# A change to a kernel

A Trainium2 kernel in Tile. Each change is traced through the code before it is run; then its result is given, and at the end why.

## The inputs

From the reference program:

~~~python
kernel_name = 'mk_seq_preln_d1_jaxref_r4_762ed8'
~~~

The reference program's inputs, by name, type and shape:

~~~text
L0_attn_x: float32 [8, 512, 256]
L0_attn_fWin: float32 [256, 1160]
L0_attn_fconvw: float32 [4, 1, 640]
L0_attn_fconvb: float32 [640]
L0_attn_fdtb: float32 [8]
L0_attn_fAlog: float32 [8]
L0_attn_fD: float32 [8]
L0_attn_fnormw: float32 [512]
L0_attn_fWout: float32 [512, 256]
L0_attn_bWin: float32 [256, 1160]
L0_attn_bconvw: float32 [4, 1, 640]
L0_attn_bconvb: float32 [640]
L0_attn_bdtb: float32 [8]
L0_attn_bAlog: float32 [8]
L0_attn_bD: float32 [8]
L0_attn_bnormw: float32 [512]
L0_attn_bWout: float32 [512, 256]
L0_attn_Wo: float32 [512, 256]
L0_attn_bo: float32 [256]
L0_ffn_W: float32 [256, 256]
L0_ffn_b: float32 [256]
L0_ffn_V_r: float32 [256, 32]
L0_ffn_C: float32 [256, 32]
~~~

## The kernel

This version passes the check below. Parts that the changes do not touch are left out, as marked.

~~~python
from contextlib import ExitStack
import concourse.bass as bass
import concourse.tile as tile
from concourse import mybir
from concourse.masks import make_identity
from concourse._compat import with_exitstack
F32 = mybir.dt.float32
AF = mybir.ActivationFunctionType
ALU = mybir.AluOpType
PSUM = bass.MemoryType.PSUM
DRAM = bass.MemoryType.DRAM
P = 128
NB, L, DM = 8, 512, 256
NC = L // P
DI = 512
NS = 64
NH, HD = 8, 64
NK = DM // P
NBLK = DI // P
DPROJ = 2 * DI + 2 * NS + NH
XBC0, DT0 = DI, 2 * DI + 2 * NS
NSG = 2
R = 32
EPS = 1e-5
LOG1P_TERMS = 9
@with_exitstack
def tile_bimamba_ffn(
    ctx: ExitStack,
    tc: tile.TileContext,
    x: bass.AP,
    win: bass.AP,
    conv: bass.AP,
    heads: bass.AP,
    normw: bass.AP,
    wout_t: bass.AP,
    wo: bass.AP,
    bo: bass.AP,
    w_t: bass.AP,
    b_ffn: bass.AP,
    v_t: bass.AP,
    c_t: bass.AP,
# ... lines 42 to 47 stand in the diff
    p_seed = ctx.enter_context(tc.tile_pool(name="p_seed", bufs=1, space=PSUM))
    p_proj = ctx.enter_context(tc.tile_pool(name="p_proj", bufs=3, space=PSUM))
    p_tr = ctx.enter_context(tc.tile_pool(name="p_tr", bufs=2, space=PSUM))
    p_y = ctx.enter_context(tc.tile_pool(name="p_y", bufs=2, space=PSUM))
    xin = ctx.enter_context(tc.tile_pool(name="xin", bufs=2))
    seqp = ctx.enter_context(tc.tile_pool(name="seq", bufs=2))
    small = ctx.enter_context(tc.tile_pool(name="small", bufs=2))
    convp = ctx.enter_context(tc.tile_pool(name="conv", bufs=2))
    chp = ctx.enter_context(tc.tile_pool(name="chunk", bufs=2))
    outp = ctx.enter_context(tc.tile_pool(name="outp", bufs=2))
    def ps(p, shape, name):
        return p.tile(shape, F32, name=name, tag=p.name)
    xt = {}
    def load(b, chunks=1):
        xt[b] = xin.tile([P, NC, DM], F32, name=f"x_{b}", tag="x")
        for c in range(0, NC, NC // chunks):
            cs = slice(c, c + NC // chunks)
            sp.dma_start(out=xt[b][:, cs], in_=x[b].rearrange("(c p) d -> p c d", p=P)[:, cs])
    win_sb = const.tile([P, 2, NK, DT0], F32, name="win_sb")
    wdt = const.tile([P, NK, 184], F32, name="wdt")
    conv_sb = const.tile([P, 2, NBLK + 1, 5], F32, name="conv_sb")
    normw_sb = const.tile([P, 2, NBLK], F32, name="normw_sb")
    bo_sb = const.tile([P, DM], F32, name="bo_sb")
    bf_sb = const.tile([P, DM], F32, name="bf_sb")
    dcol = const.tile([P, 2, NBLK], F32, name="dcol")
    dtb_col = const.tile([P, 1], F32, name="dtb_col")
    a_col = const.tile([P, 1], F32, name="a_col")
    def load_win(d, cols):
        sp.dma_start(out=win_sb[:, d, :, cols], in_=win[d].rearrange("(k p) n -> p k n", p=P)[:, :, cols])
    load(0, NC)
    for d in range(2):
        act.dma_start(out=conv_sb[:, d], in_=conv[d].rearrange("(k p) j -> p k j", p=P))
    load_win(0, slice(XBC0, DT0))
    load(1)
    load_win(1, slice(XBC0, DT0))
    pool.memset(wdt, 0.0)
    for d in range(2):
        act.dma_start(
            out=wdt[:, :, 56 + 64 * d:64 + 64 * d],
            in_=win[d].rearrange("(k p) n -> p k n", p=P)[:, :, DT0:DT0 + NH],
        )
        rows = slice(d * 64, (d + 1) * 64)
        for to, j in ((dtb_col, 0), (a_col, 1)):
            act.dma_start(
                out=to[rows, :], in_=heads[j, d].unsqueeze(0).unsqueeze(2).to_broadcast([NC * NSG, NH, 1])
            )
    for d in range(2):
        load_win(d, slice(0, XBC0))
    for d in range(2):
        sp.dma_start(out=normw_sb[:, d], in_=normw[d].rearrange("(k p) -> p k", p=P))
        for two in range(2):
            sp.dma_start(
                out=dcol[two * HD:(two + 1) * HD, d, :],
                in_=heads[2, d].rearrange("(k two) -> two k", two=2)[two:two + 1, :].to_broadcast([HD, NBLK]),
            )
# ... lines 103 to 110 stand in the diff
    pool.memset(zeros, 0.0)
    neghalf = const.tile([P, NC], F32, name="neghalf")
    pool.memset(neghalf, -0.5)
    samed = const.tile([P, P], F32, name="samed")
    pool.memset(samed, 0.0)
    pool.memset(samed[:64, :64], 1.0)
# ... lines 117 to 124 stand in the diff
        pool.memset(cbd[i], 0.0)
    wy = const.tile([P, 2, NBLK, DM], F32, name="wy")
    wf = const.tile([P, NK, DM], F32, name="wf")
    staged = {}
    def load_weights():
        for d in range(2):
            wot = chp.tile([P, NK, DI], F32, name=f"wot{d}", tag="lam", bufs=6)
            sp.dma_start(out=wot, in_=wout_t[d].rearrange("(k p) n -> p k n", p=P))
            wo_sb = chp.tile([P, NK, DM], F32, name=f"wo_sb{d}", tag="yg", bufs=12)
            sp.dma_start(out=wo_sb, in_=wo[d * DM:(d + 1) * DM].rearrange("(k p) n -> p k n", p=P))
            staged[d] = wot, wo_sb
        wt_sb = chp.tile([P, NK, DM], F32, name="wt_sb", tag="yg", bufs=12)
        sp.dma_start(out=wt_sb, in_=w_t.rearrange("(k p) n -> p k n", p=P))
        vt_sb = outp.tile([R, DM], F32, name="vt_sb", tag="xh2")
        sp.dma_start(out=vt_sb, in_=v_t)
        ct_sb = outp.tile([R, DM], F32, name="ct_sb", tag="xh2")
        sp.dma_start(out=ct_sb, in_=c_t)
        staged["ffn"] = wt_sb, vt_sb, ct_sb
        sp.dma_start(out=bo_sb, in_=bo.to_broadcast([P, DM]))
        sp.dma_start(out=bf_sb, in_=b_ffn.to_broadcast([P, DM]))
    def prepare_wy(d):
        wot, wo_sb = staged[d]
        for blk in range(NBLK):
            pw = ps(p_y, [P, DM], f"pwy_{d}_{blk}")
            for k in range(NK):
                pe.matmul(
                    pw, lhsT=wot[:, k, blk * P:(blk + 1) * P], rhs=wo_sb[:, k, :],
                    start=(k == 0), stop=(k == NK - 1),
                )
            act.activation(wy[:, d, blk, :], pw, AF.Copy, scale=normw_sb[:, d, blk:blk + 1])
    def prepare_wf():
        wt_sb, vt_sb, ct_sb = staged["ffn"]
        for k in range(NK):
# ... lines 158 to 169 stand in the diff
        nm = small.tile([P, n], F32, name=f"{name}_nm", tag=f"lnnm{n}")
        pool.tensor_scalar(rs, mv[:, :, 1], 1.0, EPS, ALU.mult, ALU.add)
        pool.tensor_tensor(rs, rs, neghalf[:, :n], ALU.pow)
        pool.tensor_tensor(nm, mv[:, :, 0], rs, ALU.mult)
# ... lines 174 to 188 stand in the diff
        pt = ps(p_tr, [P, L], f"pxh_{b}_{k}")
        for c in range(NC):
            pe.transpose(pt[:, c * P:(c + 1) * P], xt[b][:, c, k * P:(k + 1) * P], ident)
        act.copy(seq[b]["xhT"][:, k, :], pt)
        if k == NK - 1:
            xt.pop(b)
# ... lines 195 to 249 stand in the diff
        pt = ps(p_tr, [P, 2, P], f"pdw_{b0}")
        pe.transpose(pt[:, 0, :], dt, ident)
        pe.transpose(pt[:, 1, :], wl, ident)
        g["dw"] = sm("dw", b0, (P, 2, P), bufs=2)
        act.copy(g["dw"], pt)
        last = sm("last", b0, (P, 64))
        act.activation(last[F], fold[F], AF.Copy, scale=dec[F, P - 1:P])
        act.activation(last[W], fold[W], AF.Copy, scale=dec[W, 0:1])
        pt = ps(p_tr, [P, NC, NSG * NH], f"ptot_{b0}")
        pe.matmul(pt.rearrange("p c j -> p (c j)"), lhsT=samed, rhs=last, start=True, stop=True)
        g["tot"] = sm("tot", b0, (P, NC, NSG * NH), bufs=2)
        act.copy(g["tot"][F], pt[F])
        act.copy(g["tot"][W], pt[W, ::-1, :])
    class Block:
        def __init__(self, b, d, blk):
            self.b, self.d, self.blk, self.s = b, d, blk, seq[b]
        def project(self):
            b, d, blk, s = self.b, self.d, self.blk, self.s
            if ("xc", d) not in s and blk < NBLK:
                s["xc", d] = seqp.tile([P, NBLK, L], F32, name=f"xc_{b}_{d}", tag="xc", bufs=4)
            c0 = XBC0 + blk * P
            pp = self.pp = ps(p_proj, [P, L], f"pp_{b}_{d}_{blk}")
            for k in range(NK):
                pe.matmul(
                    pp, lhsT=win_sb[:, d, k, c0:c0 + P], rhs=s["xhT"][:, k, :],
                    start=(k == 0), stop=(k == NK - 1),
                )
            if blk == NBLK:
# ... lines 278 to 285 stand in the diff
                if self.d:
                    to, of = of, to
                dve.scalar_tensor_tensor(
                    self.acc[:, to], self.pp[:, of], self.w[:, 3 - j:4 - j], self.acc[:, to],
                    ALU.mult, ALU.add,
                )
        def silu(self):
            b, d, s = self.b, self.d, self.s
            if self.blk < NBLK:
                act.activation(self.acc, self.acc, AF.Silu)
                return
            if "bb" not in s:
                s["bb"] = seqp.tile([P, NC, P], F32, name=f"bb_{b}", tag="bb")
                s["cc"] = seqp.tile([P, NC, P], F32, name=f"cc_{b}", tag="cc")
            bs, cs = slice(0, NS), slice(NS, P)
            for to, rows in ((s["bb"], bs), (cbd[b % 2][:, :, d, :], cs), (s["cc"], cs)):
                half = to[d * NS:(d + 1) * NS]
                act.activation(
                    half if d == 0 else half[:, ::-1, :],
                    self.acc[rows, :].rearrange("p (c t) -> p c t", c=NC), AF.Silu,
                )
    def tokenwise_b(b):
        s = seq[b]
        pt = ps(p_tr, [P, NC, P], f"pbn_{b}")
        for c in range(NC - 1):
            pe.transpose(pt[:, c, :], s["bb"][:, c, :], ident)
        s["bn"] = seqp.tile([P, NC - 1, P], F32, name=f"bn_{b}", tag="bn")
        act.copy(s["bn"], pt[:, :NC - 1, :])
    def hb(ap):
        return ap.rearrange("p (h e) -> p h e", h=NH)
    class Pair:
        def __init__(self, b, c):
            self.b, self.c, self.s = b, c, seq[b]
            self.cn = (c, NC - 1 - c)
            self.tcol = [slice(n * P, (n + 1) * P) for n in self.cn]
            self.name = f"{b}_{c}"
            self.r0 = [d * 64 + (n * NSG + self.s["i"]) * NH for d, n in enumerate(self.cn)]
            self.xdt, self.xw = {}, {}
        def tile(self, tag, shape, bufs=2, d=""):
            return chp.tile(list(shape), F32, name=f"{tag}_{self.name}_{d}", tag=tag, bufs=bufs)
        def fetch(m):
            m.lam = [m.tile("lam", (P, NH, P), 6, d) for d in range(2)]
            for d in range(2):
                sp.dma_start(out=m.lam[d].rearrange("p h t -> p (h t)"), in_=m.spread("dat", d, P))
        def fetch_dec(m):
            if m.c:
                m.dec = m.tile("dec", (P, NH, P))
                for d in range(2):
                    sp.dma_start(
                        out=m.dec[d * NS:(d + 1) * NS].rearrange("p h t -> p (h t)"),
                        in_=m.spread("dec", d, NS),
                    )
        def spread(m, key, d, rows):
            of = m.s["g"][key][m.r0[d]:m.r0[d] + NH, :]
            return of.rearrange("h t -> (h t)").unsqueeze(0).to_broadcast([rows, NH * P])
        def scale_c(m):
            if m.c:
                pool.tensor_tensor(
                    m.dec, m.dec, m.s["cc"][:, m.c, :].unsqueeze(1).to_broadcast([P, NH, P]), ALU.mult
                )
        def scan(m, d):
            for a in range(2):
                lam = m.lam[d].rearrange("p (a h) t -> p a (h t)", a=2)[:, a, :]
                sd = seed
                if d:
                    lam, sd = lam[:, ::-1], seed[:, ::-1]
                dve.tensor_tensor_scan(lam, lam, sd, 0.0, ALU.mult, ALU.add)
        def turn(m, d):
            pt = ps(p_tr, [P, DI], f"pxs_{m.name}_{d}")
            for blk in range(NBLK):
                pe.transpose(pt[:, blk * P:(blk + 1) * P], m.s["xc", d][:, blk, m.tcol[d]], ident)
            m.xw[d] = m.tile("xs", (P, DI), 4, d)
            act.copy(m.xw[d], pt)
        def scale_x(m, d):
            dw = m.s["g"]["dw"]
            cols = slice(m.r0[d], m.r0[d] + NH)
            m.xdt[d] = m.tile("xdt", (P, DI), 4, d)
            for j, to in ((0, m.xdt[d]), (1, m.xw[d])):
                if j == 0 or m.c < NC - 1:
                    pool.tensor_tensor(
                        hb(to), hb(m.xw[d]), dw[:, j, cols].unsqueeze(2).to_broadcast([P, NH, HD]), ALU.mult
                    )
        def cb(m):
            m.pcb = ps(p_tr, [P, 2, P], f"cb_{m.name}")
            pe.matmul(
                m.pcb.rearrange("p d t -> p (d t)"), lhsT=m.s["bb"][:, m.c, :],
                rhs=cbd[m.b % 2][:, m.c].rearrange("p d t -> p (d t)"), start=True, stop=True,
            )
        def mix(m, d):
            dve.tensor_tensor(
                m.lam[d], m.lam[d], m.pcb[:, d, :].unsqueeze(1).to_broadcast([P, NH, P]), ALU.mult
            )
        def skip(m, d):
            yg = m.s["yg", d, m.cn[d]] = m.tile("yg", (P, NBLK, P), 12, d)
            for blk in range(NBLK):
                act.activation(
                    yg[:, blk, :], m.s["xc", d][:, blk, m.tcol[d]], AF.Copy, scale=dcol[:, d, blk:blk + 1]
                )
        def gate(m, d):
            if d == 0:
                m.sz = m.tile("sz", (P, 2, NBLK, P))
            pz = ps(p_proj, [P, NBLK, P], f"pz_{m.name}_{d}")
            for blk in range(NBLK):
                for k in range(NK):
                    pe.matmul(
# ... lines 391 to 397 stand in the diff
                m.h_new = m.tile("h", (P, DI))
                pool.tensor_tensor(
                    hb(m.h_new), hb(m.s["h"]), tot.unsqueeze(2).to_broadcast([P, NH, HD]), ALU.mult
                )
        def outputs(m):
            m.py = [ps(p_y, [P, NBLK, P], f"py_{m.name}_{d}") for d in range(2)]
            def add(d, h, lhsT, rhs, first, last):
                blk, two = divmod(h, 2)
                pe.matmul(
                    m.py[d][two * HD:(two + 1) * HD, blk, :], lhsT=lhsT, rhs=rhs, start=first, stop=last,
                    skip_group_check=True,
                )
            order = [(d, 2 * blk + two) for blk in range(NBLK) for d in range(2) for two in range(2)]
            if m.c:
                for d, h in order:
                    rows = slice(d * NS, (d + 1) * NS)
                    add(d, h, m.s["h"][rows, h * HD:(h + 1) * HD], m.dec[rows, h, :], h < 2, False)
            for d in range(2):
                for h in range(NH):
                    add(d, h, m.xdt[d][:, h * HD:(h + 1) * HD], m.lam[d][:, h, :], m.c == 0 and h < 2, h >= NH - 2)
# ... lines 418 to 424 stand in the diff
            if m.c == 0:
                m.h_new = m.tile("h", (P, DI))
                act.copy(m.h_new, pst)
            else:
                dve.tensor_tensor(m.h_new, m.h_new, pst, ALU.add)
            m.s["h"] = m.h_new
# ... lines 431 to 452 stand in the diff
            self.rows = slice(c * P, (c + 1) * P)
        def load(t):
            t.x1 = outp.tile([P, 1, DM], F32, name=f"x1_{t.name}", tag="x1", bufs=4)
            sp.dma_start(out=t.x1[:, 0, :], in_=x[t.b, t.rows, :])
        def bias1(t):
            pool.tensor_tensor(t.x1[:, 0, :], t.x1[:, 0, :], bo_sb, ALU.add)
        def project(t):
            t.pm = ps(p_proj if t.b == NB - 1 else p_y, [P, 2, DM], f"pm_{t.name}")
            for d in range(2):
                yg = t.s.pop(("yg", d, t.c))
                for blk in range(NBLK):
                    pe.matmul(
                        t.pm[:, d, :], lhsT=yg[:, blk, :], rhs=wy[:, d, blk, :],
                        start=(blk == 0), stop=(blk == NBLK - 1),
                    )
        def residual(t):
            for d in range(2):
# ... lines 470 to 480 stand in the diff
            for k in range(NK):
                pe.transpose(pt[:, k, :], t.xh[:, k * P:(k + 1) * P], ident)
# ... lines 483 to 518 stand in the diff
    pairs = {i: Pair(*order[i]) for i in range(2)}
    for i in range(2):
# ... lines 521 to 540 stand in the diff
            k += m
# ... lines 542 to 560 stand in the diff
        when(begun(i - 2), "store")
        for j in range(n):
# ... lines 563 to 652 stand in the diff
    from concourse.bass_utils import run_bass_kernel_spmd
    g = {k: np.asarray(v) for k, v in inputs.items()}
    def both(name):
        return [g[f"L0_attn_f{name}"], g[f"L0_attn_b{name}"]]
    arrays = {
        "x": g["L0_attn_x"],
        "win": np.stack(both("Win")),
        "conv": np.stack(
            [np.concatenate([w[:, 0, :].T, b[:, None]], axis=1) for w, b in zip(both("convw"), both("convb"))]
        ),
        "heads": np.stack([np.stack(both(n)) for n in ("dtb", "Alog", "D")]),
        "normw": np.stack(both("normw")),
        "wout_t": np.stack([w.T for w in both("Wout")]),
        "wo": g["L0_attn_Wo"],
# ... lines 667 to 674 left out
    args = [
        nc.dram_tensor(k, v.shape, mybir.dt.from_np(v.dtype), kind="ExternalInput").ap()
        for k, v in arrays.items()
    ]
    args.append(nc.dram_tensor("out_0_dram", (NB, L, DM), F32, kind="ExternalOutput").ap())
# ... lines 680 to 683 left out
~~~

## The check

Each version is built for the chip and then run in the instruction-level simulator with its race detector on. The run must end, and the outputs must be finite and agree with the reference within bounds. A version can fail by a data race, a semaphore race, a deadlock, NaN or inf, wrong values, a read of memory that it has not written, or a refusal by the build. The simulator fills memory that was never written with NaN and refuses most reads of bytes that still belong to an earlier tile. Tile gives a tile its slot at its first write; tiles of one tag take their slots in the order in which the code first writes them, while other ready work may be reordered; a deadlock over slots is found when the kernel is built.

## Change 1, to the kernel above

~~~diff
--- before.py
+++ after.py
@@ -42,6 +42,18 @@
     out: bass.AP,
 ):
     nc = tc.nc
+    traced = nc.cur_bb.bb.instructions
+    pinned = {"upto": len(traced)}
+    def pin():
+        for i in traced[pinned["upto"]:]:
+            if i.engine in pinned:
+                tc.add_manual_dep(
+                    i, pinned[i.engine].name,
+                    mybir.DependencyInfo(mybir.DependencyClass.NoSync, mybir.DependencyReason.DATA),
+                    reason="order",
+                )
+            pinned[i.engine] = i
+        pinned["upto"] = len(traced)
     pe, dve, act, pool, sp = nc.tensor, nc.vector, nc.scalar, nc.gpsimd, nc.sync
     const = ctx.enter_context(tc.tile_pool(name="const", bufs=1))
     dram = ctx.enter_context(tc.tile_pool(name="dram", bufs=2, space=DRAM))
@@ -103,8 +115,6 @@
     ident = const.tile([P, P], F32, name="ident")
     make_identity(nc, ident)
     seed = p_seed.tile([P, NC * P], F32, name="seed")
-    for j in range(NC):
-        dve.tensor_copy(seed[:, j * P:(j + 1) * P], ident)
     ones = const.tile([P, 1], F32, name="ones")
     pool.memset(ones, 1.0)
     zeros = const.tile([P, P], F32, name="zeros")
@@ -117,8 +127,6 @@
     pool.memset(samed[64:, 64:], 1.0)
     fold = const.tile([P, 64], F32, name="fold")
     pool.tensor_tensor(fold, ident[:, :64], ident[:, 64:], ALU.add)
-    act.activation(a_col, a_col, AF.Exp)
-    dve.tensor_scalar(a_col, a_col, -1.0, None, ALU.mult)
     cbd = []
     for i in range(2):
         cbd.append(const.tile([P, NC, 2, P], F32, name=f"cbd{i}"))
@@ -158,12 +166,13 @@
             pw = ps(p_y, [P, DM], f"pwf_{k}")
             pe.matmul(pw, lhsT=vt_sb[:, k * P:(k + 1) * P], rhs=ct_sb, start=True, stop=True)
             dve.tensor_tensor(wf[:, k, :], pw, wt_sb[:, k, :], ALU.add)
-    def statistics(src, n, name):
-        st = small.tile([P, n, 6], F32, name=f"{name}_st", tag=f"st{n}")
-        mv = small.tile([P, n, 2], F32, name=f"{name}_mv", tag=f"mv{n}")
-        for c in range(n):
-            dve.bn_stats(st[:, c, :], src[:, c, :])
-            dve.bn_aggr(mv[:, c, :], st[:, c, :])
+    def statistics(src, n, name, only=None, mv=None):
+        if mv is None:
+            mv = small.tile([P, n, 2], F32, name=f"{name}_mv", tag=f"mv{n}")
+        for c in range(n) if only is None else only:
+            st = small.tile([P, 6], F32, name=f"{name}_st{c}", tag="st", bufs=4)
+            dve.bn_stats(st, src[:, c, :])
+            dve.bn_aggr(mv[:, c, :], st)
         return mv
     def scales(mv, n, name):
         rs = small.tile([P, n], F32, name=f"{name}_rs", tag=f"lnrs{n}")
@@ -174,15 +183,16 @@
         pool.tensor_scalar(nm, nm, -1.0, None, ALU.mult)
         return rs, nm
     seq = {b: {} for b in range(NB)}
-    def norm1(b, at_once=NC):
-        xh = xt[b]
-        for c0 in range(0, NC, at_once):
-            name = f"ln1_{b}_{c0}"
-            rs, nm = scales(statistics(xh[:, c0:c0 + at_once], at_once, name), at_once, name)
-            for c in range(at_once):
-                act.activation(
-                    xh[:, c0 + c, :], xh[:, c0 + c, :], AF.Identity, bias=nm[:, c:c + 1], scale=rs[:, c:c + 1]
-                )
+    def stats1(b, c0):
+        seq[b]["mv"] = statistics(xt[b], NC, f"ln1_{b}", range(c0, c0 + 2), seq[b].get("mv"))
+    def scales1(b):
+        seq[b]["rsnm"] = scales(seq[b].pop("mv"), NC, f"ln1_{b}")
+    def norm1(b):
+        rs, nm = seq[b].pop("rsnm")
+        for c in range(NC):
+            act.activation(
+                xt[b][:, c, :], xt[b][:, c, :], AF.Identity, bias=nm[:, c:c + 1], scale=rs[:, c:c + 1]
+            )
     def turn1(b, k):
         if k == 0:
             seq[b]["xhT"] = seqp.tile([P, NK, L], F32, name=f"xhT_{b}", tag="xhT", bufs=3)
@@ -195,55 +205,66 @@
     def sm(name, b0, shape=(P, P), bufs=1):
         return small.tile(list(shape), F32, name=f"{name}_{b0}", tag=name, bufs=bufs)
     F, W = slice(0, 64), slice(64, P)
-    def steps(b0):
-        pd = ps(p_tr, [P, 4, P], f"pdt_{b0}")
-        v, e, z, u = (pd[:, j, :] for j in range(4))
+    def steps_v(b0):
+        pd = ps(p_tr, [P, P], f"pdt_{b0}")
         n = 0
         for i in range(NSG):
             for c in range(NC):
                 w0 = 56 - (c * NSG + i) * NH
                 for k in range(NK):
                     pe.matmul(
-                        v, lhsT=wdt[:, k, w0:w0 + P], rhs=seq[b0 + i]["xhT"][:, k, c * P:(c + 1) * P],
+                        pd, lhsT=wdt[:, k, w0:w0 + P], rhs=seq[b0 + i]["xhT"][:, k, c * P:(c + 1) * P],
                         start=(n == 0), stop=(n == NSG * NC * NK - 1),
                     )
                     n += 1
-        r, dt, dec, wl = (sm(k, b0) for k in ("r", "dt", "dec", "wl"))
-        act.activation(v, v, AF.Identity, bias=dtb_col[:, 0:1])
-        act.activation(e, v, AF.Abs)
-        act.activation(e, e, AF.Exp, scale=-1.0)
-        dve.tensor_scalar(z, e, 2.0, None, ALU.add)
-        dve.reciprocal(r, z)
-        dve.tensor_tensor(z, e, r, ALU.mult)
-        act.activation(u, z, AF.Square)
-        dve.tensor_scalar(v, v, 0.0, None, ALU.max)
-        pol = r
-        dve.tensor_scalar(pol, u, 1.0 / (2 * LOG1P_TERMS - 1), None, ALU.mult)
-        for j in range(LOG1P_TERMS - 2, 0, -1):
-            dve.scalar_tensor_tensor(pol, pol, 1.0 / (2 * j + 1), u, ALU.add, ALU.mult)
-        dve.scalar_tensor_tensor(pol, pol, 1.0, z, ALU.add, ALU.mult)
-        dve.scalar_tensor_tensor(dt, pol, 2.0, v, ALU.mult, ALU.add)
-        pda = u
-        dve.tensor_scalar(pda, dt, a_col[:, 0:1], -1e30, ALU.mult, ALU.max)
-        act.activation(pda, pda, AF.Exp)
-        da = r
-        act.copy(da, pda)
-        dve.tensor_tensor_scan(dec[F], pda[F], zeros[F], 1.0, ALU.mult, ALU.add)
-        dve.tensor_tensor_scan(dec[W, ::-1], pda[W, ::-1], zeros[W], 1.0, ALU.mult, ALU.add)
-        dve.memset(wl[F, P - 1:P], 1.0)
-        dve.memset(wl[W, 0:1], 1.0)
-        dve.tensor_tensor_scan(wl[F, P - 2::-1], pda[F, P - 1:0:-1], zeros[F, 1:], 1.0, ALU.mult, ALU.add)
-        dve.tensor_tensor_scan(wl[W, 1:], pda[W, :P - 1], zeros[W, 1:], 1.0, ALU.mult, ALU.add)
-        pool.tensor_tensor(wl, wl, dt, ALU.mult)
-        dve.memset(da[F, 0:1], 0.0)
-        dve.memset(da[W, P - 1:P], 0.0)
-        g = {"rows": (dt, wl, dec)}
-        g["dat"] = dram.tile([P, P], F32, name=f"dat_{b0}", tag="dat")
-        g["dec"] = dram.tile([P, P], F32, name=f"dec_{b0}", tag="dec")
-        sp.dma_start(out=g["dat"], in_=da)
-        sp.dma_start(out=g["dec"], in_=dec)
-        for i in range(NSG):
-            seq[b0 + i]["g"], seq[b0 + i]["i"] = g, i
+        v = sm("v", b0)
+        act.activation(v, pd, AF.Identity, bias=dtb_col[:, 0:1])
+        return v
+    class Steps:
+        def __init__(self, b0, v):
+            self.b0, self.v = b0, v
+            self.r, self.dt, self.dec, self.wl = (sm(k, b0) for k in ("r", "dt", "dec", "wl"))
+        def begin(m):
+            pzu = ps(p_tr, [P, 2, P], f"pzu_{m.b0}")
+            m.z, m.u = pzu[:, 0, :], pzu[:, 1, :]
+            act.activation(m.u, m.v, AF.Abs)
+            act.activation(m.u, m.u, AF.Exp, scale=-1.0)
+        def ratio(m):
+            dve.tensor_scalar(m.z, m.u, 2.0, None, ALU.add)
+            dve.reciprocal(m.r, m.z)
+            dve.tensor_tensor(m.z, m.u, m.r, ALU.mult)
+            act.activation(m.u, m.z, AF.Square)
+        def series(m):
+            pol, u = m.r, m.u
+            dve.tensor_scalar(pol, u, 1.0 / (2 * LOG1P_TERMS - 1), None, ALU.mult)
+            for j in range(LOG1P_TERMS - 2, 0, -1):
+                dve.scalar_tensor_tensor(pol, pol, 1.0 / (2 * j + 1), u, ALU.add, ALU.mult)
+            dve.scalar_tensor_tensor(pol, pol, 1.0, m.z, ALU.add, ALU.mult)
+            dve.tensor_scalar(u, m.v, 0.0, None, ALU.max)
+            dve.scalar_tensor_tensor(m.dt, pol, 2.0, u, ALU.mult, ALU.add)
+            dve.tensor_scalar(u, m.dt, a_col[:, 0:1], -1e30, ALU.mult, ALU.max)
+            act.activation(u, u, AF.Exp)
+            m.da = m.v
+            act.copy(m.da, u)
+        def decays(m):
+            dec, wl, da, u = m.dec, m.wl, m.da, m.u
+            dve.memset(wl[F, P - 1:P], 1.0)
+            dve.memset(wl[W, 0:1], 1.0)
+            dve.tensor_tensor_scan(wl[F, P - 2::-1], u[F, P - 1:0:-1], zeros[F, 1:], 1.0, ALU.mult, ALU.add)
+            dve.tensor_tensor_scan(wl[W, 1:], u[W, :P - 1], zeros[W, 1:], 1.0, ALU.mult, ALU.add)
+            dve.memset(da[F, 0:1], 0.0)
+            dve.memset(da[W, P - 1:P], 0.0)
+            dve.tensor_tensor_scan(dec[F], u[F], zeros[F], 1.0, ALU.mult, ALU.add)
+            dve.tensor_tensor_scan(dec[W, ::-1], u[W, ::-1], zeros[W], 1.0, ALU.mult, ALU.add)
+            g = {"rows": (m.dt, wl, dec)}
+            g["dat"] = dram.tile([P, P], F32, name=f"dat_{m.b0}", tag="dat")
+            g["dec"] = dram.tile([P, P], F32, name=f"dec_{m.b0}", tag="dec")
+            sp.dma_start(out=g["dat"], in_=da)
+            sp.dma_start(out=g["dec"], in_=dec)
+            for i in range(NSG):
+                seq[m.b0 + i]["g"], seq[m.b0 + i]["i"] = g, i
+        def weigh(m):
+            pool.tensor_tensor(m.wl, m.wl, m.dt, ALU.mult)
     def steps_by_token(b0):
         g = seq[b0]["g"]
         dt, wl, dec = g.pop("rows")
@@ -278,8 +299,9 @@
                 self.acc = convp.tile([P, L], F32, name=f"acc_{b}_{d}", tag="acc")
             else:
                 self.acc = s["xc", d][:, blk, :]
-            w = self.w = conv_sb[:, d, blk, :]
-            act.activation(self.acc, pp, AF.Identity, bias=w[:, 4:5], scale=w[:, 3:4])
+            self.w = conv_sb[:, d, blk, :]
+        def tap(self):
+            act.activation(self.acc, self.pp, AF.Identity, bias=self.w[:, 4:5], scale=self.w[:, 3:4])
         def convolve(self):
             for j in range(1, 4):
                 to, of = slice(j, L), slice(0, L - j)
@@ -391,7 +413,9 @@
                         pz[:, blk, :], lhsT=win_sb[:, d, k, blk * P:(blk + 1) * P],
                         rhs=m.s["xhT"][:, k, m.tcol[d]], start=(k == 0), stop=(k == NK - 1),
                     )
-            act.activation(m.sz[:, d], pz, AF.Silu)
+            m.pz = pz
+        def gate_silu(m, d):
+            act.activation(m.sz[:, d], m.pz, AF.Silu)
         def decay_state(m):
             if 0 < m.c < NC - 1:
                 tot = m.s["g"]["tot"][:, m.c, m.s["i"] * NH:(m.s["i"] + 1) * NH]
@@ -418,7 +442,7 @@
         def add_state(m):
             if m.c == NC - 1:
                 return
-            pst = ps(p_y, [P, DI], f"pst_{m.name}")
+            pst = ps(p_proj, [P, DI], f"pst_{m.name}")
             for d in range(2):
                 rows = slice(d * NS, (d + 1) * NS)
                 pe.matmul(pst[rows, :], lhsT=m.s["bn"][:, m.c, rows], rhs=m.xw[d], start=True, stop=True)
@@ -431,22 +455,26 @@
         def evict(m, d):
             yg = m.s["yg", d, m.cn[d]]
             dve.tensor_tensor(yg, m.py[d], yg, ALU.add)
+        def times_gate(m, d):
+            yg = m.s["yg", d, m.cn[d]]
             pool.tensor_tensor(yg, yg, m.sz[:, d], ALU.mult)
         def square(m, d):
             act.activation(m.sz[:, d], m.s["yg", d, m.cn[d]], AF.Square)
+        def norm_sum(m):
+            m.ss = ps(p_tr, [P, 2], f"ss_{m.name}")
+            for d in range(2):
+                pe.matmul(m.ss[:, d:d + 1], lhsT=m.sz[:, d, 0, :], rhs=ones, start=True, stop=True)
+        def norm_mean(m):
+            m.rs = small.tile([P, 2], F32, name=f"rms_{m.name}", tag="rms", bufs=8)
+            dve.tensor_scalar(m.rs, m.ss, 1.0 / DI, EPS, ALU.mult, ALU.add)
+        def norm_power(m):
+            pool.tensor_tensor(m.rs, m.rs, neghalf[:, :2], ALU.pow)
+            for d in range(2):
+                m.s["rs", d, m.cn[d]] = m.rs[:, d:d + 1]
         def presum(m):
             sq = m.sz
             pool.tensor_tensor(sq[:, :, :2], sq[:, :, :2], sq[:, :, 2:], ALU.add)
             pool.tensor_tensor(sq[:, :, 0], sq[:, :, 0], sq[:, :, 1], ALU.add)
-        def rms(m):
-            ss = ps(p_tr, [P, 2], f"ss_{m.name}")
-            for d in range(2):
-                pe.matmul(ss[:, d:d + 1], lhsT=m.sz[:, d, 0, :], rhs=ones, start=True, stop=True)
-            rs = small.tile([P, 2], F32, name=f"rms_{m.name}", tag="rms", bufs=8)
-            dve.tensor_scalar(rs, ss, 1.0 / DI, EPS, ALU.mult, ALU.add)
-            pool.tensor_tensor(rs, rs, neghalf[:, :2], ALU.pow)
-            for d in range(2):
-                m.s["rs", d, m.cn[d]] = rs[:, d:d + 1]
     class Tail:
         def __init__(self, b, c):
             self.b, self.c, self.s, self.name = b, c, seq[b], f"{b}_{c}"
@@ -470,11 +498,13 @@
                 dve.scalar_tensor_tensor(
                     t.x1[:, 0, :], t.pm[:, d, :], t.s["rs", d, t.c], t.x1[:, 0, :], ALU.mult, ALU.add
                 )
-            mv = statistics(t.x1, 1, f"ln2_{t.name}")
-            t.rs, t.nm = scales(mv, 1, f"ln2_{t.name}")
+            t.mv = statistics(t.x1, 1, f"ln2_{t.name}")
+        def scales(t):
+            t.rs, t.nm = scales(t.mv, 1, f"ln2_{t.name}")
         def norm2(t):
             t.xh = outp.tile([P, DM], F32, name=f"xh2_{t.name}", tag="xh2")
             act.activation(t.xh, t.x1[:, 0, :], AF.Identity, bias=t.nm, scale=t.rs)
+        def bias2(t):
             pool.tensor_tensor(t.x1[:, 0, :], t.x1[:, 0, :], bf_sb, ALU.add)
         def turn(t):
             pt = ps(p_tr, [P, NK, P], f"pxt_{t.name}")
@@ -483,36 +513,75 @@
             t.xT = outp.tile([P, NK, P], F32, name=f"xT_{t.name}", tag="xT")
             act.copy(t.xT, pt)
         def ffn(t):
-            pf = ps(p_y, [P, DM], f"pf_{t.name}")
+            t.pf = ps(p_y, [P, DM], f"pf_{t.name}")
             for k in range(NK):
-                pe.matmul(pf, lhsT=t.xT[:, k, :], rhs=wf[:, k, :], start=(k == 0), stop=(k == NK - 1))
-            dve.tensor_tensor(t.x1[:, 0, :], pf, t.x1[:, 0, :], ALU.add)
+                pe.matmul(t.pf, lhsT=t.xT[:, k, :], rhs=wf[:, k, :], start=(k == 0), stop=(k == NK - 1))
+        def add_ffn(t):
+            dve.tensor_tensor(t.x1[:, 0, :], t.pf, t.x1[:, 0, :], ALU.add)
         def store(t):
             sp.dma_start(out=out[t.b, t.rows, :], in_=t.x1[:, 0, :])
     blocks = [(d, blk) for blk in [NBLK, *range(NBLK)] for d in range(2)]
-    norm1(0, 1)
-    for k in range(NK):
-        turn1(0, k)
     first = {key: Block(0, *key) for key in blocks}
-    def whole(*keys):
-        for key in keys:
-            first[key].project()
-        for key in keys:
-            first[key].convolve()
-        for key in keys:
-            first[key].silu()
-    whole((0, NBLK), (0, 0))
+    xh = xt[0]
+    halves = []
+    for c0 in range(0, NC, 2):
+        mv = statistics(xh[:, c0:c0 + 2], 2, f"ln1_0_{c0}")
+        halves.append(scales(mv, 2, f"ln1_0_{c0}"))
+    for half, (rs, nm) in enumerate(halves):
+        c = 2 * half
+        act.activation(xh[:, c, :], xh[:, c, :], AF.Identity, bias=nm[:, 0:1], scale=rs[:, 0:1])
+        c += 1
+        dve.tensor_scalar(xh[:, c, :], xh[:, c, :], rs[:, 1:2], nm[:, 1:2], ALU.mult, ALU.add)
+    seq[0]["xhT"] = seqp.tile([P, NK, L], F32, name="xhT_0", tag="xhT", bufs=3)
+    pt = [ps(p_tr, [P, L], f"pxh_0_{k}") for k in range(NK)]
+    for c in range(NC):
+        for k in range(NK):
+            pe.transpose(pt[k][:, c * P:(c + 1) * P], xh[:, c, k * P:(k + 1) * P], ident)
+    act.copy(seq[0]["xhT"][:, 0, :], pt[0])
+    dve.tensor_copy(seq[0]["xhT"][:, 1, :], pt[1])
+    xt.pop(0)
+    for j in range(NC):
+        dve.tensor_copy(seed[:, j * P:(j + 1) * P], ident)
+    def projected(*key):
+        first[key].project()
+        first[key].tap()
+    projected(0, NBLK)
+    projected(0, 0)
+    projected(0, 1)
+    stats1(1, 0)
+    first[0, NBLK].convolve()
+    stats1(1, 2)
+    scales1(1)
     norm1(1)
     for k in range(NK):
         turn1(1, k)
-    steps(0)
-    whole((1, NBLK), (0, 1))
-    whole((1, 0), (1, 1))
+    first[0, NBLK].silu()
+    v = steps_v(0)
+    st = Steps(0, v)
+    st.begin()
+    act.activation(a_col, a_col, AF.Exp)
+    first[0, 0].convolve()
+    dve.tensor_scalar(a_col, a_col, -1.0, None, ALU.mult)
+    st.ratio()
+    first[0, 0].silu()
+    projected(1, NBLK)
+    first[0, 1].convolve()
+    st.series()
+    first[0, 1].silu()
+    projected(1, 0)
+    first[1, NBLK].convolve()
+    st.decays()
+    st.weigh()
+    first[1, NBLK].silu()
+    projected(1, 1)
     load_weights()
+    first[1, 0].convolve()
+    tokenwise_b(0)
     steps_by_token(0)
-    whole((0, 2), (1, 2))
-    tokenwise_b(0)
-    whole((0, 3), (1, 3))
+    first[1, 0].silu()
+    projected(0, 2)
+    first[1, 1].convolve()
+    first[1, 1].silu()
     load(2)
     order = [(b, c) for b in range(NB) for c in range(NC)]
     n = len(order)
@@ -521,20 +590,44 @@
         pairs[i].fetch()
         pairs[i].fetch_dec()
     q = pairs[0]
-    for d in range(2):
-        q.scan(d)
-        q.turn(d)
-        q.scale_x(d)
     q.cb()
-    for d in range(2):
-        q.mix(d)
-        q.skip(d)
-        q.gate(d)
+    projected(1, 2)
+    first[0, 2].convolve()
+    first[0, 2].silu()
+    projected(0, 3)
+    first[1, 2].convolve()
+    first[1, 2].silu()
+    projected(1, 3)
+    q.scan(0)
+    first[0, 3].convolve()
+    first[0, 3].silu()
+    q.turn(0)
+    q.scale_x(0)
+    q.mix(0)
+    first[1, 3].convolve()
+    q.skip(0)
+    first[1, 3].silu()
+    q.gate(0)
+    q.gate_silu(0)
+    q.turn(1)
+    q.scale_x(1)
+    q.gate(1)
+    q.gate_silu(1)
+    q.skip(1)
+    prepare_wy(0)
+    prepare_wy(1)
+    prepare_wf()
+    q.scan(1)
+    q.mix(1)
+    pin()
     todo = {}
     for b in range(1, NB):
-        share = ((b - 1, 0, 4), (b - 1, 1, 3), (b - 1, 2, 3))
-        if b > 1:
-            share = ((b - 2, 3, 2), (b - 1, 0, 3), (b - 1, 1, 3), (b - 1, 2, 2))
+        if b == 1:
+            share = ((0, 0, 4), (0, 1, 3), (0, 2, 3))
+        elif b % NSG:
+            share = ((b - 2, 3, 3), (b - 1, 0, 3), (b - 1, 1, 2), (b - 1, 2, 2))
+        else:
+            share = ((b - 2, 3, 3), (b - 1, 0, 1), (b - 1, 1, 3), (b - 1, 2, 3))
         k = 0
         for bb, c, m in share:
             todo[bb, c] = [Block(b, *blocks[k + j]) for j in range(m)]
@@ -542,19 +635,22 @@
     ends = [(b, c) for b in range(NB) for c in (1, 2, 0, 3)]
     begin = [min(j + NC - 1, n - 1 + (j % NC) // 2) if j >= n - NC else j + NC - 1 for j in range(n)]
     tails = {}
-    nothing = None
-    def when(t, what):
+    def when(t, *what):
         for one in t if isinstance(t, list) else [t]:
             if one is not None:
-                getattr(one, what)()
+                for w in what:
+                    getattr(one, w)()
     def begun(at):
         return [tails[j] for j in range(n) if begin[j] == at]
+    st = late = before = None
     for i in range(n + 3):
         p, q = pairs.get(i), pairs.get(i + 1)
         b, c = order[i] if i < n else (NB, 0)
         t, t0 = begun(i), begun(i - 1)
         work = todo.get((b, c), [])
         work = work + [None] * (4 - len(work))
+        even = b % NSG == 0
+        ahead = b + 2 if even else b + 1
         if i + 2 < n:
             pairs[i + 2] = Pair(*order[i + 2])
             pairs[i + 2].fetch()
@@ -563,90 +659,101 @@
             if begin[j] == i + 1:
                 tails[j] = Tail(*ends[j])
                 tails[j].load()
-        if c == 2 and b + 3 < NB:
+        if even and c == 0 and b + 3 < NB:
             load(b + 3)
-        if q:
-            q.scan(0)
+        if not even and c == 1 and b + 3 < NB:
+            load(b + 3)
+        when(t0, "scales", "norm2", "bias2")
+        when(before, "norm_power")
         if p:
             p.decay_state()
-        if q:
-            q.scale_c()
-        when(t, "bias1")
+        when(late, "silu")
         if p:
             p.outputs()
-        when(t0, "norm2")
+            for d in range(2):
+                p.evict(d)
+                p.times_gate(d)
+            p.add_state()
+        if q:
+            for d in range(2):
+                q.turn(d)
         when(work[0], "project")
         if p:
             for d in range(2):
-                p.evict(d)
-            if i + 2 < n:
-                pairs[i + 2].fetch_dec()
-            p.add_state()
+                p.square(d)
+        when(work[0], "tap")
+        when(t0, "turn")
         if q:
-            for d in range(2):
-                q.turn(d)
-        if p:
-            for d in range(2):
-                p.square(d)
+            q.cb()
+            q.gate(0)
+            q.gate_silu(0)
+            for d in range(2):
+                q.scale_x(d)
+        if st and c == 0:
+            st.begin()
+            st.ratio()
         if q:
-            q.scan(1)
-            for d in range(2):
-                q.scale_x(d)
-            q.cb()
-        when(work[0], "convolve")
+            for d in range(2):
+                q.scan(d)
+            q.skip(0)
+        when(work[0], "convolve", "silu")
+        if q:
+            q.mix(0)
+            q.mix(1)
+        if st and c == 0:
+            st.series()
+            st.decays()
+            st.weigh()
+        when(t0, "ffn", "add_ffn")
+        when(t, "bias1")
         if p:
             p.presum()
         if q:
-            q.skip(0)
-        when(t, "project")
+            q.scale_c()
+        when(t, "project", "residual")
+        if even and 1 <= c <= 2 and ahead + 1 < NB:
+            stats1(ahead + 1, 2 * c - 2)
+        if even and c == 0 and ahead < NB:
+            stats1(ahead, 2)
+            if b == 0:
+                stats1(ahead, 0)
+            scales1(ahead)
+        if not even and c == 3 and b + 3 < NB:
+            stats1(b + 3, 0)
+        if even and c == 2 and ahead + 1 < NB:
+            scales1(ahead + 1)
+        when(work[1], "project", "tap")
         if q:
-            q.mix(0)
-        when(work[0], "silu")
-        when(work[1], "project")
-        if q:
-            q.gate(0)
+            q.skip(1)
         when(work[1], "convolve")
         if q:
-            q.skip(1)
-        when(work[2], "project")
-        if q:
-            q.mix(1)
+            q.gate(1)
+            q.gate_silu(1)
         when(work[1], "silu")
-        when(t, "residual")
-        when(t0, "turn")
-        if q:
-            q.gate(1)
-        when(work[2], "convolve")
-        when(work[2], "silu")
-        when(work[3], "project")
-        when(t0, "ffn")
         if p:
-            p.rms()
-        when(work[3], "convolve")
-        when(work[3], "silu")
+            p.norm_sum()
+            p.norm_mean()
+        if c == 0 and b + 1 < NB:
+            tokenwise_b(b + 1)
+        for w in work[2:]:
+            when(w, "project", "tap", "convolve")
+        if b == 0:
+            when(work[3], "silu")
+        late, before = work[2], p
+        if i + 2 < n:
+            pairs[i + 2].fetch_dec()
+        if even and c in (1, 3) and ahead < NB:
+            one = ahead + (c == 3)
+            norm1(one)
+            turn1(one, 0)
+            turn1(one, 1)
+            if c == 3:
+                st = Steps(ahead, steps_v(ahead))
+        if not even and c == 1 and st:
+            steps_by_token(ahead)
+            st = None
         pairs.pop(i, None)
-        if b == 0 and c < 2:
-            prepare_wy(c)
-        if b == 0 and c == 2:
-            prepare_wf()
-        if b + 1 < NB:
-            if c == 0:
-                tokenwise_b(b + 1)
-            if b % NSG == 0 and b + 2 < NB:
-                if c == 1:
-                    norm1(b + 2)
-                if c == 2:
-                    turn1(b + 2, 0)
-                    turn1(b + 2, 1)
-                if c == 3:
-                    norm1(b + 3)
-            if b % NSG == 1:
-                if c == 0:
-                    turn1(b + 2, 0)
-                    turn1(b + 2, 1)
-                    steps(b + 1)
-                if c == 1:
-                    steps_by_token(b + 1)
+        pin()
 def kernel(**inputs):
     import numpy as np
     import concourse.bacc as bacc
~~~

### Trace

1. The diff, hunk by hunk.
- Top: `pin()` adds a NoSync edge from each traced instruction to the previous one on the same engine, SP included.
- Seed copies and the `a_col` ops move later.
- `statistics` gets tag `st` (bufs 4) and a partial `mv`; `norm1` splits into `stats1`, `scales1`, `norm1`.
- `steps` becomes `steps_v` plus `Steps`: `v` in SBUF (bufs 1), `pzu` in p_tr.
- `Block.tap`, `gate_silu`, `times_gate`, `norm_sum`/`norm_mean`/`norm_power`, `scales`, `bias2` and `add_ffn` are splits.
- `pst` moves from p_y to p_proj.
- The prologue is rewritten; `share`, the loop order and `late`/`before` are new; `pin()` closes the prologue and each trip.

2. What does pinning change? Code order on each engine becomes a hard order. Data edges also go forward in code order. So a cycle can arise only where a tile's first write comes, in code order, before the last access of the tile whose slot it needs, and something ties the two together. Each tag's live count in code order must therefore be taken against its `bufs`.

3. p_tr (2 banks), prologue. `pt[0]` and `pt[1]` are both open and both copied out. `turn1(1,k)` opens one at a time. `pdt` ends at the `v` activation. `pzu` lives from `begin` to the last scan in `decays`, and `tokenwise_b(0)` comes after that. `pcb` lives from `q.cb()` to `q.mix(1)`, with `turn(0)` and `turn(1)` one at a time beside it: two. In the loop, at b=1, c=0, `q.cb` and `st.begin` hold both banks. Up to `q.mix(1)` the code opens no other tile in p_tr. The count fits.

4. p_proj (3 banks). `projected(0, NBLK)`, `(0,0)` and `(0,1)` fill three; `first[0, NBLK].convolve()` frees one, and `(1, NBLK)` comes only after `first[0, 0].convolve()`. After that two are open at a time. In the loop `pst` is consumed inside `add_state`, then one `pp` and one `pz` are open. p_y holds `py` for two directions until `evict`, then `pf`, then `pm`, each consumed before the next. These fit.

5. Is the softplus arithmetic intact? `z = u + 2`, `r = 1/z`, `z = u*r`, `u = z^2`; `pol` uses `u` and `z` before `u` becomes `max(v,0)`; `dt = 2*pol + u`; `u` then holds the exponent's argument and its exp. `act.copy(m.da, u)` overwrites `v` only after the max has read it. `a_col` is exponentiated and negated before `series`. Each VectorE op has at most one PSUM tensor input, as the Trainium skill's PSUM page demands. Same values as before.

6. Statistics before use. At b=0, c=0, `stats1(2, 2)`, `stats1(2, 0)`, `scales1(2)`; `norm1(2)` at c=1. For 3: halves at c=1 and c=2, scales at c=2, norm at c=3. For 4: the first half at b=1, c=3, after `load(4)` at b=1, c=1; the second at b=2, c=0. The last pair, 6 and 7, follows at b=3, c=3 and b=4. Every `mv` column is written before `scales` reads it.

7. Shares: 4+3+3, 3+3+2+2 and 3+1+3+3 all give 10 blocks. The NBLK blocks are always the first two, silu'd before `tokenwise_b(b + 1)`. `late` silu of the last share runs at c=3 ahead of `q.turn` for (b+1, 0). xc (4): `xc_2_0` is tapped at i=3; pair (0,3) last read `xc_0` at i=2. xhT (3): `xhT_3` at i=3, `xhT_0` last gated at i=2. Both fit under pinning.

8. `lam` (6): `wot0`, `wot1` and pairs 0 and 1 fill it; pair 2 is fetched at i=0, after both `prepare_wy` calls in the prologue. `yg` (12) peaks around nine or ten. `dec` (2): the fetch for i+2 is at the end of trip i, after `p.outputs()`. `x` (2): `load(4)` at b=1, c=1 follows `norm1(2)`/`turn1(2)` at b=0, c=1. No problem.

9. Norms: pair 30's `norm_power` runs at i=31 through `before`, ahead of `residual` of the tails of chunks 1 and 2 in that trip. Pair 31's runs at i=32, ahead of the last two. Keys exist when read.

10. `x1`, tag `x1`, bufs=4, now under a pinned SP queue. First write: `sp.dma_start(out=t.x1[:, 0, :], ...)` in `load`, run in the trip where `begin[j] == i + 1`. Last read: `store`, run by `when(begun(i - 2), "store")`. In a middle trip, i=10: store of tail 5 (begin 8), load of tail 8 (begin 11); live 6, 7, 8, so three.

11. The end. For j=28..31, `min(j + 3, 31 + (j % 4)//2)` gives 31, 31, 32, 32; j=27 begins at 30, j=26 at 29.
- i=30: store of 25; loads of 28 and 29 (begin 31). Live: 26, 27, 28, 29: four, full.
- i=31: store of 26 frees one; loads of 30 and 31 (begin 32). Tail 30 takes that slot. Live: 27, 28, 29, 30. Tail 31 is the fifth.
- i=32: `begun(30)` is tail 27, whose store stands here.

So the first write of `x1` for tail 31 needs the slot of tail 27, 28, 29 or 30, and every one of their stores comes at i=32 or later.

12. Could the old freedom resolve it? Before the change nothing tied a load to a later store on SP, so the store of 27 could be scheduled ahead of the waiting load of 31. Now both are `sp` DMAs. `pin()` at the end of i=31 chains store 26, load 30, load 31, and at the end of i=32 it puts the store of 27 behind the last of these: `if i.engine in pinned: tc.add_manual_dep(i, pinned[i.engine].name, ...)`. Load 31 waits for the slot release; the release waits for store 27; store 27 waits for load 31. No line in the loop changes `bufs=4` on `x1` or moves the store ahead. The cycle closes at build time, on every schedule.

13. Other tail tags in those trips: `xh2` (2) holds the two normalised tails until their `turn`; `xT` (2) holds both until `ffn`; `mv1` (2) holds both until `scales`. They fit, so `x1` is the only tag over its count.

14. Weighing: arithmetic, banks, shares and norm ordering hold up. The one fault is the five live `x1` tiles in four slots once SP is held to code order. It depends only on `traced` seeing the SP instructions, which is what `pin` is written for. The forecast is that the scheduler finds a deadlock over slots while the kernel is built.

Verdict before the run: it deadlocks (chance of passing: 10 in 100).

### Result

The version deadlocked.

~~~text
DeadlockException: Deadlock detected!
Tile x1_7_3_6178 (needed by I-6179, InstDMACopy from kernel.py::484) is waiting for a slot of tag 'x1' of pool 'outp' (bufs=4); all of that tag's slots are held by x1_6_3_5871, x1_7_0_6176, x1_7_1_6025, x1_7_2_6027.
If the tiles on a line above must be live at the same time, raise bufs= for their tag or give some of them another tag.
  line 787, in kernel: with tile.TileContext(nc) as tc:
~~~

## Trying a fix

Steps 11 and 12 found it: `x1_7_3` is tail 31, and holders `x1_6_3`, `x1_7_1`, `x1_7_2`, `x1_7_0` are tails 27 to 30. A repair can place store 27 before load 31 on SP; delaying that load needs no extra SBUF, unlike a fifth slot.

~~~diff
--- before.py
+++ after.py
@@ -659,4 +659,5 @@
             if begin[j] == i + 1:
                 tails[j] = Tail(*ends[j])
+            if i == begin[j] - (j < n - 1):
                 tails[j].load()
         if even and c == 0 and b + 3 < NB:
~~~

Tail 31 is still created at i=31, so `begun(32)` finds it, but its load comes at i=32, after the store of tail 27 and before `bias1`. Live `x1` tiles are 27 to 30 at i=31 and 28 to 31 at i=32: four. The `add_ffn` that store 27 needs stands at i=31, so the order has no cycle. Other tags are unchanged. The remaining risk is a fault the build stop hid, such as a race or wrong values elsewhere in the rewrite. Chance of passing: 87 in 100.

The patched version passed the check.

The run confirms that loading tail 31 in its own trip clears the deadlock, and that it hid no fault which the check finds; the patched version was not run on a chip. The patch cures the fault and keeps `pin()` and the rest of the change. It gives up one prefetch: the load of tail 31 now stands in the trip of its `bias1`. Another place to mend is `bufs=4` on `x1`; no run tested a fifth slot.

## Why change 1 failed

Once an engine is held to code order, an access on it that frees a slot must come before a first write on it that needs that slot. The rule follows from slots being given at the first write and from the `NoSync` edges of `pin()`, a link read from the code. The store, load and `begin` lines stand in the original kernel too; without `pin()`, the store of tail 27 could be ordered ahead of load 31.

On a chip. The build stops while the instructions are being ordered, so no program exists and nothing reaches a chip.

The trace in hindsight. The forecast was right. Steps 11 and 12 decided it, and both hold. The recount agrees on `begin` 30, 31, 31, 32, 32 for tails 27 to 31, on three live `x1` tiles in trip 10, and on ten blocks in each share. The condition left in step 14, that `traced` sees the SP instructions, fits the result. No deciding step rested on left-out lines. Step 4 puts every `pm` in p_y, but `project` takes p_proj for the tails of `NB - 1`; those run after the last blocks and gates, one `pm` at a time, so the count still fits. The trace named no second fault, and the patched version, which changes only when tail 31 is loaded, passed.

To carry over. When a change pins each engine to code order, count every tag's live tiles in code order through the last, irregular trips, and check that the last access that releases a slot is written before the first write that needs it, wherever both are on the same queue or other edges put that access behind that write.
